# A change to a kernel

A Trainium2 kernel in raw Bass. Each change is traced through the code before it is run; then its result is given, and at the end why.

## The inputs

From the reference program:

~~~python
kernel_name = 'mk_xattn_seq_d2_seqx_r8_9d7c83'
~~~

The reference program's inputs, by name, type and shape:

~~~text
x: float32 [32, 64, 128]
ctx_768: float32 [32, 64, 96]
L0_xattn_Wq1: float32 [128, 1024]
L0_xattn_Wk1: float32 [128, 1024]
L0_xattn_Wv1: float32 [128, 1024]
L0_xattn_Wo1: float32 [1024, 128]
L0_xattn_bo1: float32 [128]
L0_xattn_Wq2: float32 [128, 1024]
L0_xattn_Wk2: float32 [96, 1024]
L0_xattn_Wv2: float32 [96, 1024]
L0_xattn_Wo2: float32 [1024, 128]
L0_xattn_bo2: float32 [128]
L0_xattn_Wp: float32 [128, 1024]
L0_xattn_bp: float32 [1024]
L0_xattn_Wf: float32 [512, 128]
L0_xattn_bf: float32 [128]
L0_xattn_g1: float32 [128]
L0_xattn_b1: float32 [128]
L0_xattn_g2: float32 [128]
L0_xattn_b2: float32 [128]
L0_xattn_g3: float32 [128]
L0_xattn_b3: float32 [128]
L1_xattn_Wq: float32 [128, 128]
L1_xattn_bq: float32 [128]
L1_xattn_Wk: float32 [96, 128]
L1_xattn_bk: float32 [128]
L1_xattn_Wv: float32 [96, 128]
L1_xattn_bv: float32 [128]
L1_xattn_Wo: float32 [128, 128]
L1_xattn_bo: float32 [128]
L1_xattn_ln_g: float32 [128]
L1_xattn_ln_b: float32 [128]
L1_xattn_W1: float32 [128, 512]
L1_xattn_b1: float32 [512]
L1_xattn_W2: float32 [512, 128]
L1_xattn_b2: float32 [128]
~~~

## The kernel

This version passes the check below. Parts that the changes do not touch are left out, as marked.

~~~python
import concourse.bass as bass
from concourse import mybir
from contextlib import ExitStack
F32 = mybir.dt.float32
F32R = mybir.dt.float32r
ACT = mybir.ActivationFunctionType
ALU = mybir.AluOpType
AX = mybir.AxisListType
B, N, D, C = 32, 64, 128, 96
H, DH = 16, 64
H1 = D // H
FF = 4 * D
EPS = 1e-5
ROWS = 128
TILES = B * N // ROWS
T = 2
GB = T * ROWS // N
GR = T * ROWS
GROUPS = TILES // T
PAIRS = H // 2
BANK = 512
SELF, CROSS, GEGLU, CROSS2, FFN = range(5)
PHASES = 5
WITH_CTX = (CROSS, CROSS2)
K_BY_DVE = (3, 4)
Z_BY_ACT = (0, 1, 2)
def copiers(kind, i):
    if kind in ("fa", "fb"):
        return 1, 1
    if kind == "wt":
        return (1, 0) if i % 2 == 0 else (0, 1)
    if kind == "k":
        return (0, 1) if i in K_BY_DVE else (1, 0)
    if kind == "z":
        return (2, 0) if i in Z_BY_ACT else (1, 1)
    if kind in ("x", "qk", "at", "up1"):
        return 1, 0
    return 0, 1
class Step:
    def __init__(self, phase, first, turn=None, turns=1):
        self.phase, self.first, self.turn, self.turns = phase, first, turn, turns
        self.parity = first % 2
    def ahead(self, k):
        if self.first + k < GROUPS:
            return Step(self.phase, self.first + k, self.turn, self.turns)
        assert self.turn is None
        return Step(self.phase + 1, self.first + k - GROUPS) if self.phase + 1 < PHASES else None
    def before(self):
        return Step(self.phase, self.first - 1, self.turn, self.turns) if self.first > 0 else None
    def at(self, scale, offset=0):
        if self.turn is None:
            return self.first * scale + offset
        return self.turn * (2 * scale) + (self.first * scale + offset)
class Counts:
    def __init__(self):
        self.total, self.value, self.uses, self.start = {}, {}, [], {}
        self.fold(SELF)
        self.x(SELF, 0)
        self.x(SELF, 1)
        self.fold(CROSS)
        self.p(SELF, 0)
        for p in range(PHASES):
            for g in range(GROUPS):
                self.group(p, g)
    def tick(self, name, key, n=1):
        self.total[name] = self.total.get(name, 0) + n
        self.value[(name, *key)] = self.total[name]
    def use(self, kind, p, g, i=0):
        self.tick("full", (kind, p, g, i))
        for name, n in zip(("act", "dve"), copiers("up1" if kind == "up" and p == FFN else kind, i)):
            self.tick(name, (kind, p, g, i), n)
        self.uses.append((kind, p, g, i))
    def fold(self, p):
        for kind, n in (("wt", 6), ("fa", 4), ("fb", 4)):
            for i in range(n):
                self.use(kind, p, 0, i)
    def x(self, p, g):
        if p != CROSS2:
            for name in ("stats", "mean", "rstd", "biased"):
                self.tick(name, (p, g))
            if p == FFN:
                self.tick("summed2", (p, g))
        self.tick("normed", (p, g))
        if p != CROSS2:
            self.tick("high", (p, g))
            self.tick("rest", (p, g))
        if p in WITH_CTX:
            self.tick(f"ctx{g % 2}", (p, g), 16)
            self.tick("ctx_turned", (p, g))
        self.use("x", p, g)
    def p(self, p, g):
        for kind, n in {SELF: [("k", 8)], CROSS: [("k", 8)], CROSS2: [("qk", 1), ("v", 1)]}.get(p, [("up", 4)]):
            for i in range(n):
                self.use(kind, p, g, i)
                if kind == "up" and p == GEGLU:
                    self.tick("gelu", (p, g, i))
        if p == CROSS2:
            for t in range(T):
                self.tick("masked", (p, g, t))
    def group(self, p, g):
        self.start[("act", p, g)] = self.total["act"]
        self.start[("dve", p, g)] = self.total["dve"]
        self.start[("uses", p, g)] = len(self.uses)
        one, two = Step(p, g).ahead(1), Step(p, g).ahead(2)
        if p in (SELF, CROSS):
            for t in range(T):
                self.softmax(p, g, t)
            if one.phase != GEGLU:
                self.p(one.phase, one.first)
            for t in range(T):
                for i in range(4):
                    self.use("z", p, g, 4 * t + i)
# ... lines 113 to 147 left out
    def softmax(self, p, g, t):
        for name in ("scores", "max", "shifted", "exp"):
            self.tick(name, (p, g, t))
        if p != CROSS2:
            for name in ("sums", "recip", "probs"):
                self.tick(name, (p, g, t))
    def turned(self, p, g, t):
        for c in range(2):
            self.tick("turned", (p, g, t, c))
        self.tick("pt_act", (p, g, t))
        if p != CROSS2:
            self.tick("pt_dve", (p, g, t))
    def finish(self, p, g):
        self.use("at", p, g)
        self.use("wo", p, g)
    def linear(self, of, step):
        v = of(step.first)
        if step.turn is None:
            return v
        per = of(step.first + 2) - v
        for n in range(1, step.turns):
            assert of(step.first + 2 * n) == v + n * per, step
        return step.turn * per + v
    def at(self, name, step, *rest, kind=None):
        head = (name,) if kind is None else (name, kind)
        tail = rest if kind is None else (rest or (0,))
        return self.linear(lambda g: self.value[(*head, step.phase, g, *tail)], step)
    def start_of(self, name, step):
        return self.linear(lambda g: self.start[(name, step.phase, g)], step)
    def bank(self, kind, step, i=0):
        return self.uses.index((kind, step.phase, step.first, i)) % 3
def attention_blocks(nc, w, out):
    cnt = Counts()
    ctx = ExitStack()
    with ctx:
        def sb(name, shape, dt=F32):
            return ctx.enter_context(nc.sbuf_tensor(name, shape, dt))
        def ps(name, shape):
            return ctx.enter_context(nc.psum_tensor(name, shape, F32))
        def sem(name):
            return ctx.enter_context(nc.semaphore(name))
# ... lines 189 to 215 left out
        kt = sb("kt", [D, GB, H, N])
# ... lines 217 to 235 left out
        BIAS = 100
        FIRST_VECTORS = {G1: "L0_xattn_g1", B1_: "L0_xattn_b1", BIAS + BO1: "L0_xattn_bo1"}
        VECTORS = {G2: "L0_xattn_g2", B2_: "L0_xattn_b2", G3: "L0_xattn_g3", B3_: "L0_xattn_b3", G4: "L1_xattn_ln_g",
# ... lines 239 to 244 left out
        full = sem("stage_full")
        act = sem("stage_copied_act")
        dve = sem("stage_copied_dve")
        scores = sem("scores")
        maxed = sem("maxed")
# ... lines 250 to 286 left out
        def row_slice(buf, step, t=0, n=1):
            return buf[:, bass.ds(step.at(T * D, t * D), n * D)]
        def each_group(eng, body, tail_ffn=2):
            for p in range(PHASES):
                lead, tail = (2 if p == CROSS2 else 0), (tail_ffn if p == FFN else 2)
                for g in range(lead):
                    body(Step(p, g))
                turns = (GROUPS - tail - lead) // 2
                with eng.Fori(0, turns) as turn:
                    body(Step(p, lead, turn, turns))
                    body(Step(p, lead + 1, turn, turns))
                for g in range(GROUPS - tail, GROUPS):
                    body(Step(p, g))
        def halves(ap):
            return ap.rearrange("p (h n) -> p h n", n=N)
        def loads_of(p):
            for key, name in zip("kqv", ("Wk", "Wq", "Wv")):
                k = C if p == CROSS and key != "q" else D
                yield key, raw[p][key][0:k, :], w[f"L0_xattn_{name}{p + 1}"]
            yield "o", raw[p]["o"].rearrange("p (a d) -> p a d", d=D), \
                w[f"L0_xattn_Wo{p + 1}"].rearrange("(a p) d -> p a d", p=128)
        def parts(kind, buf, c, e, k):
            if kind == "fa":
                return buf[0:k, 8 * c:8 * c + 8, :].rearrange("p (q e) d -> p q e d", e=2)[:, :, e, :]
            return buf[0:k, e, 4 * c:4 * c + 4, :]
        def key_copy(s, i):
            bank = stage[cnt.bank("k", s, i)]
            return (kt[:, :, 2 * i:2 * i + 2, :].rearrange("p b h n -> p h b n"),
                    bank[:, :].rearrange("p (h b n) -> p h b n", h=2, b=GB))
        def value_copy(s, i, b):
            t, e, c = i // 4, i // 2 % 2, i % 2
            bank = stage[cnt.bank("z", s, i)]
            return (zt[64 * e:64 * e + 64, 2 * t + b, 4 * c:4 * c + 4, :],
                    bank[64 * b:64 * b + 64, :].rearrange("p (a d) -> p a d", a=4))
        block = ctx.enter_context(nc.Block())
        @block.sync
        def _(sp):
            x = w["x"].rearrange("b n d -> (b n) d").rearrange("(t p) d -> p t d", p=ROWS)
            def load_rows(q):
                n = TILES // 4
                sp.dma_start(rows[:, q * n * D:(q + 1) * n * D].rearrange("p (t d) -> p t d", d=D),
                             x[:, q * n:(q + 1) * n, :]).then_inc(loaded_rows[q > 0], 16)
            def load_vector(dst, name, signal):
                if dst < BIAS:
                    v = w[name].rearrange("(c p) -> p c", p=128)
                    with nc.allow_non_contiguous_dma(reason="vectors of at most 1024 values"):
                        sp.dma_start(cols[:, dst:dst + v.shape[1]], v).then_inc(signal, 16)
                else:
                    sp.dma_start(bias[:, dst - BIAS, :], w[name][None, :].to_broadcast([128, D])).then_inc(signal, 16)
            for key, dst, s in loads_of(SELF):
                sp.dma_start(dst, s).then_inc(loaded_w[SELF][key], 16)
            load_rows(0)
            for dst, name in FIRST_VECTORS.items():
                load_vector(dst, name, loaded_first)
            for key, dst, s in loads_of(CROSS):
                sp.dma_start(dst, s).then_inc(loaded_w[CROSS][key], 16)
            for q in range(1, 4):
                load_rows(q)
            for dst, name in VECTORS.items():
                load_vector(dst, name, loaded_small)
            for dst, s in ((wp[:, :], w["L0_xattn_Wp"]), (w1[:, :], w["L1_xattn_W1"]),
                           (wf[:, :, :], w["L0_xattn_Wf"].rearrange("(a p) d -> p a d", p=128)),
                           (w2[:, :, :], w["L1_xattn_W2"].rearrange("(a p) d -> p a d", p=128)),
                           (wq1[:, :], w["L1_xattn_Wq"]), (wk1[:, :], w["L1_xattn_Wk"]),
                           (wv1[:, :], w["L1_xattn_Wv"]), (wo1[:, :], w["L1_xattn_Wo"])):
                sp.dma_start(dst, s).then_inc(loaded_ffn, 16)
            c = w["ctx_768"].rearrange("b n d -> (b n) d").rearrange("(t p) d -> p t d", p=ROWS)
            def load_ctx(step):
                sp.dma_start(ctx_in[step.parity][:, :, :],
                             c[:, bass.ds(step.at(T), T), :]).then_inc(ctx_loaded[step.parity], 16)
            for p in WITH_CTX:
                for g in range(2):
                    if p == CROSS2:
                        sp.wait_ge(ctx_turned, cnt.at("ctx_turned", Step(CROSS, GROUPS - 2 + g)))
                    load_ctx(Step(p, g))
                with sp.Fori(0, GROUPS // 2 - 1) as turn:
                    for g in range(2):
                        sp.wait_ge(ctx_turned, cnt.at("ctx_turned", Step(p, g, turn, GROUPS // 2 - 1)))
                        load_ctx(Step(p, g + 2, turn, GROUPS // 2 - 1))
            o = out.rearrange("b n d -> (b n) d").rearrange("(t p) d -> p t d", p=ROWS)
            def store(step):
                sp.wait_ge(dve, cnt.at("dve", step, kind="down"))
                sp.dma_start(o[:, bass.ds(step.at(T), T), :],
                             row_slice(rows2, step, 0, T).rearrange("p (t d) -> p t d", d=D)).then_inc(stored, 16)
            with sp.Fori(0, GROUPS // 2 - 1) as turn:
                store(Step(FFN, 0, turn, GROUPS // 2 - 1))
                store(Step(FFN, 1, turn, GROUPS // 2 - 1))
            store(Step(FFN, GROUPS - 2))
            store(Step(FFN, GROUPS - 1))
            sp.wait_ge(stored, 16 * GROUPS)
        @block.tensor
        def _(pe):
            def stage_for(kind, step, i=0):
                n = cnt.uses.index((kind, step.phase, step.first, i))
                return n, stage[n % 3]
            def wait_stage(n, group):
                if group is not None:
                    into = n - cnt.start[("uses", group.phase, group.first)]
                    if into == 2:
                        pe.wait_ge(dve, cnt.start_of("dve", group))
                    if into < 3:
                        return
# ... lines 389 to 393 left out
                if a:
                    pe.wait_ge(act, cnt.at("act", Step(p, g, turn, turns), i, kind=kind))
                if v:
                    pe.wait_ge(dve, cnt.at("dve", Step(p, g, turn, turns), i, kind=kind))
            def three(dst, weights, moving, start=True):
                (wh, wr), (mh, mr) = weights, moving
                nc.tensor.matmul(dst, wh, mh, start=start, stop=False)
                nc.tensor.matmul(dst, wh, mr, start=False, stop=False)
                return nc.tensor.matmul(dst, wr, mh, start=False, stop=True)
            def fold(p):
                s0 = Step(p, 0)
                for m, key in enumerate("kqv"):
                    k = C if p == CROSS and key != "q" else D
                    pe.wait_ge(loaded_w[p][key], 16)
                    for c in range(2):
                        n, bank = stage_for("wt", s0, 2 * m + c)
                        wait_stage(n, None)
                        for q in range(4):
                            last = nc.tensor.transpose(bank[:, q * 128:q * 128 + k],
                                                       raw[p][key][0:k, (4 * c + q) * 128:(4 * c + q + 1) * 128],
                                                       ident[0:k, 0:k])
                        last.then_inc(full, 1)
                pe.wait_ge(act, cnt.at("act", s0, 4, kind="wt"))
                pe.wait_ge(dve, cnt.at("dve", s0, 5, kind="wt"))
                k = kdim[p]
                for i in range(4):
                    c, e = divmod(i, 2)
                    n, bank = stage_for("fa", s0, i)
                    wait_stage(n, None)
                    for q in range(4):
                        last = nc.tensor.matmul(bank[0:k, q * D:(q + 1) * D],
                                                turned_w["k"][64 * e:64 * e + 64, 4 * c + q, 0:k],
                                                turned_w["q"][64 * e:64 * e + 64, 4 * c + q, :], start=True, stop=True)
                    last.then_inc(full, 1)
                pe.wait_ge(loaded_w[p]["o"], 16)
                for i in range(4):
                    c, e = divmod(i, 2)
                    n, bank = stage_for("fb", s0, i)
                    wait_stage(n, None)
                    for q in range(4):
                        last = nc.tensor.matmul(bank[0:k, q * D:(q + 1) * D],
                                                turned_w["v"][64 * e:64 * e + 64, 4 * c + q, 0:k],
                                                raw[p]["o"][64 * e:64 * e + 64, (4 * c + q) * D:(4 * c + q + 1) * D],
                                                start=True, stop=True)
                    last.then_inc(full, 1)
            def x_step(s, group):
                n, bank = stage_for("x", s)
                wait_stage(n, group)
                pe.wait_ge(normed, cnt.at("normed", s))
                if s.phase in WITH_CTX:
                    pe.wait_ge(ctx_loaded[s.parity], cnt.at(f"ctx{s.parity}", s))
                    for t in range(T):
                        last = nc.tensor.transpose(bank[0:C, GR + t * ROWS:GR + (t + 1) * ROWS],
# ... lines 447 to 450 left out
                last.then_inc(full, 1)
            def p_step(s, group):
                par = s.parity
                if s.phase != CROSS2:
                    pe.wait_ge(rest, cnt.at("rest", s))
                if s.phase in (SELF, CROSS):
                    k = kdim[s.phase]
                    if s.phase == SELF and group is None:
                        pe.wait_ge(act, cnt.at("act", Step(SELF, 0), 3, kind="fb"))
                        pe.wait_ge(dve, cnt.at("dve", Step(SELF, 0), 3, kind="fb"))
                    for i in range(8):
                        n, bank = stage_for("k", s, i)
                        wait_stage(n, group)
                        for e in range(2):
                            last = three(bank[:, e * GR:(e + 1) * GR],
                                         [m[0:k, 2 * i + e, :] for m in fold_a[s.phase]],
                                         [m[0:k, :] for m in src[par]])
                        last.then_inc(full, 1)
                elif s.phase == CROSS2:
                    n, bank = stage_for("qk", s)
                    wait_stage(n, group)
                    nc.tensor.matmul(bank[:, 0:GR], wq1[:, :], xT[par][:, :], start=True, stop=True)
                    nc.tensor.matmul(bank[:, GR:2 * GR], wk1[:, :], cT[par][:, :], start=True, stop=True)\
                        .then_inc(full, 1)
                    n, bank = stage_for("v", s)
                    wait_stage(n, group)
                    for t in range(T):
                        last = nc.tensor.matmul(bank[:, t * D:(t + 1) * D], cT[par][:, t * ROWS:(t + 1) * ROWS],
                                                wv1[:, :], start=True, stop=True)
                    last.then_inc(full, 1)
                else:
                    if s.turn is None and s.first == 0:
                        pe.wait_ge(rest_w, 1 if s.phase == GEGLU else 2)
                    for i in range(4):
                        n, bank = stage_for("up", s, i)
                        wait_stage(n, group)
                        if s.phase == GEGLU:
                            three(bank[:, 0:GR], [m[:, i * 128:(i + 1) * 128] for m in wp_s], [m[:, :] for m in src[par]])
                            last = three(bank[:, GR:2 * GR], [m[:, FF + i * 128:FF + (i + 1) * 128] for m in wp_s],
                                         [m[:, :] for m in src[par]])
                        else:
                            last = three(bank[:, 0:GR], [m[:, i * 128:(i + 1) * 128] for m in w1_s],
                                         [m[:, :] for m in src[par]])
                        last.then_inc(full, 1)
            def scores_step(s, t):
                if s.phase == CROSS2:
                    pe.wait_ge(masked, cnt.at("masked", s, t))
                stat = (qT if s.phase == CROSS2 else xT)[s.parity]
                for c in range(2):
                    for b in range(2):
                        last = nc.tensor.matmul(scp[64 * b:64 * b + 64, 2 * t + c, :],
                                                stat[:, (2 * t + b) * N:(2 * t + b + 1) * N],
                                                kt[:, 2 * t + b, 8 * c:8 * c + 8, :], start=True, stop=True)
                last.then_inc(scores, 1)
            def z_step(s, banks):
                k = kdim[s.phase]
                for i in banks:
                    t, e, c = i // 4, i // 2 % 2, i % 2
                    n, bank = stage_for("z", s, i)
                    wait_stage(n, s)
                    last = three(bank[:, :], [m[0:k, t * ROWS:(t + 1) * ROWS] for m in src[s.parity]],
                                 [m[0:k, e, 4 * c:4 * c + 4, :] for m in fold_b[s.phase]])
                    last.then_inc(full, 1)
            def turn_step(s, t):
                if s.phase == CROSS2:
                    pe.wait_ge(exped, cnt.at("exp", s, t))
                else:
                    pe.wait_ge(probs, cnt.at("probs", s, t))
                for c in range(2):
                    for q in range(4):
                        a = 4 * c + q
                        last = nc.tensor.transpose(scp[:, 2 * t + c, q * 128:(q + 1) * 128],
                                                   pr[t][:, a * 128:(a + 1) * 128], ident[:, :])
                    last.then_inc(turned, 1)
            def out_step(s, t):
                if t == 0:
                    bank, done = out0p, out0
                else:
                    n, bank = stage_for("out1", s)
                    wait_stage(n, s)
                    done = full
                pe.wait_ge(pt_act, cnt.at("pt_act", s, t))
                if s.phase != CROSS2:
                    pe.wait_ge(pt_dve, cnt.at("pt_dve", s, t))
                for a in range(PAIRS):
                    if s.phase != CROSS2 and a % 4 == 0:
                        i = 4 * t + 2 + a // 4
                        pe.wait_ge(act, cnt.at("act", s, i, kind="z"))
                        pe.wait_ge(dve, cnt.at("dve", s, i, kind="z"))
                    for b in range(2):
                        if s.phase == CROSS2:
                            v = 2 * (H1 + 1)
                            last = nc.tensor.matmul(bank[64 * b:64 * b + 64, a * v:(a + 1) * v],
                                                    pt[t][:, a, 64 * b:64 * b + 64],
                                                    vb[s.parity][:, 2 * t + b, a, :], start=True, stop=True)
                        else:
                            last = nc.tensor.matmul(bank[64 * b:64 * b + 64, 0:D], pt[t][:, a, 64 * b:64 * b + 64],
                                                    zt[:, 2 * t + b, a, :], start=(a == 0), stop=(a == PAIRS - 1))
                last.then_inc(done, 1)
            def at_step(s, group):
                n, bank = stage_for("at", s)
                wait_stage(n, group)
                pe.wait_ge(dve, cnt.at("dve", s, kind="out1"))
                for t in range(T):
                    last = nc.tensor.transpose(bank[:, t * ROWS:(t + 1) * ROWS], att[:, t, :], ident[:, :])
                last.then_inc(full, 1)
            def wo_step(s, group):
                n, bank = stage_for("wo", s)
                wait_stage(n, group)
                pe.wait_ge(act, cnt.at("act", s, kind="at"))
                for t in range(T):
                    last = nc.tensor.matmul(bank[:, t * D:(t + 1) * D], attT[:, t * ROWS:(t + 1) * ROWS],
                                            wo1[:, :], start=True, stop=True)
                last.then_inc(full, 1)
            def group(s):
                one, two = s.ahead(1), s.ahead(2)
                pe.wait_ge(act, cnt.start_of("act", s))
                pe.wait_ge(dve, cnt.start_of("dve", s) - 1)
                if s.phase in (SELF, CROSS):
                    scores_step(s, 0)
                    scores_step(s, 1)
                    if one.phase != GEGLU:
                        p_step(one, s)
                    z_step(s, (0, 1, 2))
                    turn_step(s, 0)
                    z_step(s, (3,))
                    out_step(s, 0)
                    z_step(s, (4, 5, 6))
                    turn_step(s, 1)
                    z_step(s, (7,))
                    if one.phase == GEGLU:
                        p_step(one, s)
                    x_step(two, s)
                    out_step(s, 1)
                elif s.phase == CROSS2:
                    before, last = s.before(), one.phase != CROSS2
                    if not last:
                        p_step(one, s)
                    scores_step(s, 1)
                    if before:
                        at_step(before, s)
                    turn_step(s, 0)
                    if before:
                        wo_step(before, s)
                    if not last:
                        x_step(two, s)
                    out_step(s, 0)
                    turn_step(s, 1)
                    if not last:
                        scores_step(one, 0)
                    out_step(s, 1)
                    if last:
                        x_step(two, s)
                        p_step(one, s)
                        at_step(s, s)
                        wo_step(s, s)
                else:
                    if one:
                        p_step(one, s)
                    if two:
                        x_step(two, s)
                    n, bank = stage_for("down", s)
                    wait_stage(n, s)
                    wd = wf if s.phase == GEGLU else w2
                    for t in range(T):
                        for i in range(FF // 128):
                            last = nc.tensor.matmul(bank[:, t * D:(t + 1) * D],
                                                    hid[s.parity][:, i, t * ROWS:(t + 1) * ROWS], wd[:, i, :],
                                                    start=(i == 0), stop=(i == FF // 128 - 1))
                    last.then_inc(full, 1)
                    if one and one.phase == CROSS2:
                        scores_step(one, 0)
            pe.wait_ge(made_ident, 2)
            fold(SELF)
            x_step(Step(SELF, 0), None)
            x_step(Step(SELF, 1), None)
            fold(CROSS)
            p_step(Step(SELF, 0), None)
            pe.wait_ge(loaded_ffn, 16 * 8)
            each_group(pe, group)
        @block.scalar
        def _(sc):
            def copy(dst, s):
                return nc.scalar.activation(dst, s, ACT.Copy)
            def fold(p):
                s0, k = Step(p, 0), kdim[p]
                for m, key in enumerate("kqv"):
                    kk = k if key != "q" else D
                    sc.wait_ge(full, cnt.at("full", s0, 2 * m, kind="wt"))
                    bank = stage[cnt.bank("wt", s0, 2 * m)]
                    copy(turned_w[key][:, 0:4, 0:kk],
                         bank[:, :].rearrange("p (q k) -> p q k", q=4)[:, :, 0:kk]).then_inc(act, 1)
                for kind, dst in (("fa", fold_a[p]), ("fb", fold_b[p])):
                    for i in range(4):
                        c, e = divmod(i, 2)
                        sc.wait_ge(full, cnt.at("full", s0, i, kind=kind))
                        bank = stage[cnt.bank(kind, s0, i)]
                        copy(parts(kind, dst[0], c, e, k),
                             bank[0:k, :].rearrange("p (q d) -> p q d", q=4)).then_inc(act, 1)
            def x_step(s):
                sc.wait_ge(full, cnt.at("full", s, kind="x"))
                bank = stage[cnt.bank("x", s)]
                if s.phase == CROSS2:
                    last = copy(xT[s.parity][:, :], bank[:, 0:GR])
                else:
                    g = {SELF: G1, CROSS: G2, GEGLU: G3, FFN: G4}[s.phase]
                    last = nc.scalar.activation(xT[s.parity][:, :], bank[:, 0:GR], ACT.Identity,
                                                scale=cols[:, g:g + 1], bias=cols[:, g + 1:g + 2])
                if s.phase in WITH_CTX:
                    last = copy(cT[s.parity][:, :], bank[0:C, GR:2 * GR])
                last.then_inc(act, 1)
                if s.phase == CROSS2:
                    return
                k = C if s.phase == CROSS else D
                sc.wait_ge(act, cnt.at("act", s, kind="x"))
                copy(src[s.parity][0][0:k, :], (cT if s.phase == CROSS else xT)[s.parity][:, :]).then_inc(high, 1)
            def p_step(s, which=None):
                par = s.parity
                if s.phase in (SELF, CROSS):
                    for i in which:
                        if i in K_BY_DVE:
                            continue
                        sc.wait_ge(full, cnt.at("full", s, i, kind="k"))
                        copy(*key_copy(s, i)).then_inc(act, 1)
                elif s.phase == CROSS2:
                    sc.wait_ge(full, cnt.at("full", s, kind="qk"))
                    bank = stage[cnt.bank("qk", s)]
                    nc.scalar.activation(qT[par][:, :], bank[:, 0:GR], ACT.Identity, bias=cols[:, BQ:BQ + 1])
                    nc.scalar.activation(kT[par][:, :], bank[:, GR:2 * GR], ACT.Identity,
                                         bias=cols[:, BK:BK + 1]).then_inc(act, 1)
                else:
                    for i in range(4):
                        sc.wait_ge(full, cnt.at("full", s, i, kind="up"))
                        bank = stage[cnt.bank("up", s, i)]
                        if s.phase == GEGLU:
                            if i >= 2:
                                sc.wait_ge(dve, cnt.at("dve", s, i - 2, kind="up"))
                            nc.scalar.activation(ge[i % 2][:, :], bank[:, GR:2 * GR], ACT.Gelu,
                                                 bias=cols[:, BP + 4 + i:BP + 5 + i]).then_inc(gelued, 1)
                        else:
                            nc.scalar.activation(hid[par][:, i, :], bank[:, 0:GR], ACT.Gelu,
                                                 bias=cols[:, BF1 + i:BF1 + i + 1]).then_inc(act, 1)
            def exp_step(s, t):
                sc.wait_ge(shifted, cnt.at("shifted", s, t))
                nc.scalar.activation(pr[t][:, :], pr[t][:, :], ACT.Exp, scale=scale[s.phase]).then_inc(exped, 1)
            def pt_step(s, t):
                banks = 2 if s.phase == CROSS2 else 1
                for c in range(banks):
                    sc.wait_ge(turned, cnt.at("turned", s, t, c))
                    last = copy(pt[t][:, 4 * c:4 * c + 4, :],
                                scp[:, 2 * t + c, :].rearrange("p (q n) -> p q n", q=4))
                last.then_inc(pt_act, 1)
            def z_step(s, banks):
                for i in banks:
                    sc.wait_ge(full, cnt.at("full", s, i, kind="z"))
                    for b in range(2 if i in Z_BY_ACT else 1):
                        copy(*value_copy(s, i, b)).then_inc(act, 1)
            def at_step(s):
                sc.wait_ge(full, cnt.at("full", s, kind="at"))
                copy(attT[:, :], stage[cnt.bank("at", s)][:, 0:GR]).then_inc(act, 1)
            def group(s):
                one, two = s.ahead(1), s.ahead(2)
                if s.phase in (SELF, CROSS):
                    exp_step(s, 0)
                    if one.phase == GEGLU:
                        z_step(s, (0,))
                        exp_step(s, 1)
                        z_step(s, (1, 2))
                    else:
                        p_step(one, range(3))
                        exp_step(s, 1)
                        p_step(one, range(3, 8))
                        z_step(s, (0, 1, 2))
                    pt_step(s, 0)
                    z_step(s, (3, 4, 5, 6))
                    pt_step(s, 1)
                    z_step(s, (7,))
                    if one.phase == GEGLU:
                        p_step(one)
                    x_step(two)
                elif s.phase == CROSS2:
                    before, last = s.before(), one.phase != CROSS2
                    if not last:
                        p_step(one)
                    exp_step(s, 0)
                    if before:
                        at_step(before)
                    pt_step(s, 0)
                    if not last:
                        x_step(two)
                    exp_step(s, 1)
                    pt_step(s, 1)
                    if last:
                        x_step(two)
                        p_step(one)
                        at_step(s)
                else:
                    if one:
                        p_step(one)
                    if two:
                        x_step(two)
            sc.wait_ge(made_ident, 2)
            nc.scalar.activation(seen_act[:, :], ident[:, 0:1], ACT.Exp)
            fold(SELF)
            sc.wait_ge(loaded_first, 16 * len(FIRST_VECTORS))
            x_step(Step(SELF, 0))
            x_step(Step(SELF, 1))
            fold(CROSS)
            p_step(Step(SELF, 0), range(8))
            sc.wait_ge(loaded_ffn, 16 * 8)
            copy(wp_s[0][:, :], wp[:, :]).then_inc(high_w, 1)
            copy(w1_s[0][:, :], w1[:, :]).then_inc(high_w, 1)
            sc.wait_ge(loaded_small, 16 * len(VECTORS))
            each_group(sc, group)
        @block.vector
        def _(ve):
            def fold_turn(p):
                s0, k = Step(p, 0), kdim[p]
                for m, key in enumerate("kqv"):
                    kk = k if key != "q" else D
                    ve.wait_ge(full, cnt.at("full", s0, 2 * m + 1, kind="wt"))
                    bank = stage[cnt.bank("wt", s0, 2 * m + 1)]
                    nc.vector.tensor_copy(turned_w[key][:, 4:8, 0:kk],
                                          bank[:, :].rearrange("p (q k) -> p q k", q=4)[:, :, 0:kk]).then_inc(dve, 1)
            def fold_rest(p, kind, dst):
                s0, k = Step(p, 0), kdim[p]
                for i in range(4):
                    c, e = divmod(i, 2)
                    ve.wait_ge(act, cnt.at("act", s0, i, kind=kind))
                    bank = stage[cnt.bank(kind, s0, i)]
                    nc.vector.tensor_tensor(parts(kind, dst[1], c, e, k),
                                            bank[0:k, :].rearrange("p (q d) -> p q d", q=4),
                                            parts(kind, dst[0].bitcast(F32), c, e, k), ALU.subtract).then_inc(dve, 1)
            def stats_step(s):
                buf = rows2 if s.phase == FFN else rows
                for t in range(T):
                    last = nc.vector.bn_stats(stats[s.parity][:, t, :], row_slice(buf, s, t))
                last.then_inc(stated, 1)
                ve.wait_ge(stated, cnt.at("stats", s))
                nc.vector.tensor_copy(seen[:, :], stats[s.parity][:, T - 1, 0:1])
                for t in range(T):
                    last = nc.vector.bn_aggr(mv[s.parity][:, t, :], stats[s.parity][:, t, :])
                last.then_inc(meaned, 1)
                ve.wait_ge(meaned, cnt.at("mean", s))
                nc.vector.tensor_scalar(veps[s.parity][:, :], mv[s.parity][:, :, 1], EPS, None, ALU.add)\
                    .then_inc(epsed, 1)
            def norm_step(s):
                if s.phase == CROSS2:
                    nc.vector.tensor_copy(xn[:, :, :], row_slice(rows, s, 0, T).rearrange("p (t d) -> p t d", t=T))\
                        .then_inc(normed, 1)
                    return
                ve.wait_ge(rooted, cnt.at("rstd", s))
                buf = rows2 if s.phase == FFN else rows
                for t in range(T):
                    last = nc.vector.tensor_scalar(xn[:, t, :], row_slice(buf, s, t), mv[s.parity][:, t, 0:1],
                                                   rstd[s.parity][:, t:t + 1], ALU.subtract, ALU.mult)
                last.then_inc(normed, 1)
            def p_step(s, which=range(4)):
                par = s.parity
                if s.phase in (SELF, CROSS):
                    for i in K_BY_DVE:
                        ve.wait_ge(full, cnt.at("full", s, i, kind="k"))
                        nc.vector.tensor_copy(*key_copy(s, i)).then_inc(dve, 1)
                elif s.phase == CROSS2 and which[0] == 0:
                    ve.wait_ge(full, cnt.at("full", s, kind="v"))
                    bank = stage[cnt.bank("v", s)]
                    for t in range(T):
                        for b in range(2):
                            for e in range(2):
                                h = slice(64 * b, 64 * b + 64)
                                v = bank[h, t * D:(t + 1) * D].rearrange("p (a e d) -> p a e d", e=2, d=H1)[:, :, e, :]
                                vv = bias[h, BV, :].rearrange("p (a e d) -> p a e d", e=2, d=H1)[:, :, e, :]
                                last = nc.vector.tensor_tensor(
                                    vb[par][64 * e:64 * e + 64, 2 * t + b, :, e * (H1 + 1):e * (H1 + 1) + H1],
                                    v, vv, ALU.add)
                    last.then_inc(dve, 1)
                elif s.phase == GEGLU:
                    for i in which:
                        ve.wait_ge(gelued, cnt.at("gelu", s, i))
                        bank = stage[cnt.bank("up", s, i)]
                        nc.vector.scalar_tensor_tensor(hid[par][:, i, :], bank[:, 0:GR], cols[:, BP + i:BP + i + 1],
                                                       ge[i % 2][:, :], op0=ALU.add, op1=ALU.mult).then_inc(dve, 1)
            def max_step(s, t):
                ve.wait_ge(scores, cnt.at("scores", s, t))
                sc3 = scp[:, 2 * t:2 * t + 2, :].rearrange("p c (h n) -> p (c h) n", n=N)
                nc.vector.tensor_reduce(mx[:, t, :], sc3, AX.X, ALU.max).then_inc(maxed, 1)
                ve.wait_ge(maxed, cnt.at("max", s, t))
                nc.vector.tensor_tensor(halves(pr[t][:, :]), sc3, mx[:, t, :, None].to_broadcast([ROWS, H, N]),
                                        ALU.subtract).then_inc(shifted, 1)
            def sum_step(s, t):
                ve.wait_ge(exped, cnt.at("exp", s, t))
                nc.vector.tensor_reduce(sm[:, t, :], halves(pr[t][:, :]), AX.X, ALU.add).then_inc(summed, 1)
                ve.wait_ge(summed, cnt.at("sums", s, t))
                nc.vector.reciprocal(rc[:, t, :], sm[:, t, :]).then_inc(recip, 1)
            def z_step(s, banks):
                for i in banks:
                    if i not in Z_BY_ACT:
                        ve.wait_ge(full, cnt.at("full", s, i, kind="z"))
                        nc.vector.tensor_copy(*value_copy(s, i, 1)).then_inc(dve, 1)
            def pt_step(s, t):
                ve.wait_ge(turned, cnt.at("turned", s, t, 1))
                nc.vector.tensor_copy(pt[t][:, 4:8, :],
                                      scp[:, 2 * t + 1, :].rearrange("p (q n) -> p q n", q=4)).then_inc(pt_dve, 1)
            def out_step(s, t):
                if t == 0:
                    ve.wait_ge(out0, cnt.at("out0", s))
                    bank = out0p
                else:
                    ve.wait_ge(full, cnt.at("full", s, kind="out1"))
                    bank = stage[cnt.bank("out1", s)]
                if s.phase == CROSS2:
                    o = bank[:, 0:H * (H1 + 1)].rearrange("p (h v) -> p h v", v=H1 + 1)
                    nc.vector.reciprocal(rc[:, t, :, None], o[:, :, H1:H1 + 1]).then_inc(normr, 1)
                    ve.wait_ge(normr, cnt.at("norm", s, t))
                    last = nc.vector.tensor_tensor(att[:, t, :].rearrange("p (h v) -> p h v", v=H1), o[:, :, 0:H1],
                                                   rc[:, t, :, None].to_broadcast([ROWS, H, H1]), ALU.mult)
                    if t == 1:
                        last.then_inc(dve, 1)
                else:
                    r = row_slice(rows, s, t)
                    last = nc.vector.tensor_tensor(r, bank[:, 0:D], r, ALU.add)
                    if t == 1:
                        last.then_inc(dve, 1)
            def wo_step(s):
                ve.wait_ge(full, cnt.at("full", s, kind="wo"))
                bank = stage[cnt.bank("wo", s)]
                nc.vector.tensor_tensor(row_slice(rows2, s, 0, T).rearrange("p (t d) -> p t d", t=T),
                                        bank[:, 0:GR].rearrange("p (t d) -> p t d", t=T),
                                        bias[:, None, BO3, :].to_broadcast([ROWS, T, D]), ALU.add).then_inc(dve, 1)
            def group(s):
                one, two = s.ahead(1), s.ahead(2)
                if s.phase in (SELF, CROSS):
                    stats_step(two)
                    max_step(s, 0)
                    max_step(s, 1)
                    if one.phase != GEGLU:
                        p_step(one)
                    sum_step(s, 0)
                    norm_step(two)
                    sum_step(s, 1)
                    z_step(s, (0, 1, 2))
                    pt_step(s, 0)
                    z_step(s, (3, 4))
                    out_step(s, 0)
                    z_step(s, (5, 6))
                    pt_step(s, 1)
                    z_step(s, (7,))
                    if one.phase == GEGLU:
                        p_step(one)
                    out_step(s, 1)
                elif s.phase == CROSS2:
                    before, last = s.before(), one.phase != CROSS2
                    max_step(s, 0)
                    if before:
                        out_step(before, 1)
                    if last:
                        max_step(s, 1)
                    if two.phase == FFN:
                        stats_step(two)
                    norm_step(two)
                    if not last:
                        p_step(one)
                        max_step(s, 1)
                    if before:
                        wo_step(before)
                    out_step(s, 0)
                    if last:
                        stats_step(s.ahead(3))
                        out_step(s, 1)
                        wo_step(s)
                else:
                    if s.phase == GEGLU:
                        if two.phase != CROSS2:
                            stats_step(two)
                        p_step(one, (0, 1))
                        norm_step(two)
                        p_step(one, (2, 3))
                    elif two:
                        norm_step(two)
                        if s.ahead(3):
                            stats_step(s.ahead(3))
                    ve.wait_ge(full, cnt.at("full", s, kind="down"))
                    if s.phase == GEGLU:
                        ve.wait_ge(biased, cnt.at("biased", s))
                    else:
                        ve.wait_ge(summed2, cnt.at("summed2", s))
                    bank = stage[cnt.bank("down", s)]
                    r = row_slice(rows if s.phase == GEGLU else rows2, s, 0, T)
                    nc.vector.tensor_tensor(r, bank[:, 0:GR], r, ALU.add).then_inc(dve, 1)
            fold_turn(SELF)
            ve.wait_ge(loaded_rows[0], 16)
            stats_step(Step(SELF, 0))
            stats_step(Step(SELF, 1))
            fold_rest(SELF, "fa", fold_a[SELF])
            norm_step(Step(SELF, 0))
            fold_rest(SELF, "fb", fold_b[SELF])
            ve.wait_ge(full, cnt.at("full", Step(SELF, 0), kind="x"))
            norm_step(Step(SELF, 1))
            fold_turn(CROSS)
            fold_rest(CROSS, "fa", fold_a[CROSS])
            fold_rest(CROSS, "fb", fold_b[CROSS])
            p_step(Step(SELF, 0))
            ve.wait_ge(loaded_rows[1], 48)
            ve.wait_ge(loaded_small, 16 * len(VECTORS))
            each_group(ve, group, tail_ffn=4)
        @block.gpsimd
        def _(gp):
            nc.gpsimd.memset(ident[:, :], 0.0).then_inc(made_ident, 1)
            gp.wait_ge(made_ident, 1)
            nc.gpsimd.affine_select(out=ident[:, :], in_=ident[:, :], compare_op=ALU.not_equal, fill=1.0, base=0,
                                    pattern=[[-1, 128]], channel_multiplier=1).then_inc(made_ident, 1)
            nc.gpsimd.memset(neghalf[:, :], -0.5).then_inc(made_half, 1)
            nc.gpsimd.memset(headmask[:, :], 1.0).then_inc(made_mask, 1)
            gp.wait_ge(made_mask, 1)
            nc.gpsimd.affine_select(out=headmask[:, :], in_=headmask[:, :], compare_op=ALU.is_ge, fill=0.0, base=0,
                                    pattern=[[-H1, H]], channel_multiplier=1).then_inc(made_mask, 1)
            gp.wait_ge(made_mask, 2)
            nc.gpsimd.affine_select(out=headmask[:, :], in_=headmask[:, :], compare_op=ALU.is_ge, fill=0.0, base=H1 - 1,
                                    pattern=[[H1, H]], channel_multiplier=-1).then_inc(made_mask, 1)
            for n in range(2):
                nc.gpsimd.memset(vb[n][:, :, :, :], 0.0).then_inc(made_vb, 1)
            gp.wait_ge(made_vb, 2)
            for n in range(2):
                for e in range(2):
                    one = (e + 1) * (H1 + 1) - 1
                    nc.gpsimd.memset(vb[n][64 * e:64 * e + 64, :, :, one:one + 1], 1.0).then_inc(made_vb, 1)
            def rstd_step(s):
                gp.wait_ge(epsed, cnt.at("rstd", s))
                nc.gpsimd.tensor_tensor(rstd[s.parity][:, :], veps[s.parity][:, :], neghalf[:, :], ALU.pow)\
                    .then_inc(rooted, 1)
            def bias_step(s):
                if s.phase == CROSS2:
                    return
                gp.wait_ge(normed, cnt.at("normed", s))
                buf = rows2 if s.phase == FFN else rows
                r = row_slice(buf, s, 0, T)
                r3 = r.rearrange("p (t d) -> p t d", t=T)
                b = {SELF: BO1, CROSS: BO2, GEGLU: BFF, FFN: BLAST}[s.phase]
                nc.gpsimd.tensor_tensor(r3, r3, bias[:, None, b, :].to_broadcast([ROWS, T, D]), ALU.add)\
                    .then_inc(biased, 1)
                if s.phase == FFN:
                    gp.wait_ge(biased, cnt.at("biased", s))
                    nc.gpsimd.tensor_tensor(r, r, row_slice(rows, s, 0, T), ALU.add).then_inc(summed2, 1)
            def rest_step(s):
                if s.phase == CROSS2:
                    return
                k = C if s.phase == CROSS else D
                gp.wait_ge(high, cnt.at("high", s))
                hp, rp = src[s.parity]
                nc.gpsimd.tensor_tensor(rp[0:k, :], (cT if s.phase == CROSS else xT)[s.parity][:, :],
                                        hp.bitcast(F32)[0:k, :], ALU.subtract).then_inc(rest, 1)
            def mask_step(s, group):
                gp.wait_ge(act, cnt.at("act", s, kind="qk"))
                for t in range(T):
                    if group.phase == CROSS2:
                        gp.wait_ge(scores, cnt.at("scores", group, t))
                    for b in (2 * t, 2 * t + 1):
                        last = nc.gpsimd.tensor_tensor(kt[:, b, :, :],
                                                       kT[s.parity][:, None, b * N:(b + 1) * N].to_broadcast([D, H, N]),
                                                       headmask[:, :, None].to_broadcast([D, H, N]), ALU.mult)
                    last.then_inc(masked, 1)
            def group(s):
                one, two = s.ahead(1), s.ahead(2)
                if s.phase != FFN and two.phase != CROSS2:
                    rstd_step(two)
                if s.phase in (SELF, CROSS):
                    bias_step(two)
                    for t in range(T):
                        gp.wait_ge(recip, cnt.at("recip", s, t))
                        nc.gpsimd.tensor_tensor(halves(pr[t][:, :]), halves(pr[t][:, :]),
                                                rc[:, t, :, None].to_broadcast([ROWS, H, N]), ALU.mult).then_inc(probs, 1)
                    rest_step(two)
                else:
                    if one and one.phase == CROSS2:
                        mask_step(one, s)
                    if one is None or one.phase == FFN:
                        three = s.ahead(3)
                        if three:
                            rstd_step(three)
                    if two:
                        rest_step(two)
                        bias_step(two)
            gp.wait_ge(loaded_first, 16 * len(FIRST_VECTORS))
            gp.wait_ge(made_half, 1)
            gp.wait_ge(made_mask, 3)
            gp.wait_ge(made_vb, 6)
            for g in range(2):
                rstd_step(Step(SELF, g))
            for g in range(2):
                bias_step(Step(SELF, g))
                rest_step(Step(SELF, g))
            for n, (whole, s) in enumerate(((wp, wp_s), (w1, w1_s))):
                gp.wait_ge(high_w, n + 1)
                nc.gpsimd.tensor_tensor(s[1][:, :], whole[:, :], s[0].bitcast(F32)[:, :], ALU.subtract).then_inc(rest_w, 1)
            gp.wait_ge(loaded_small, 16 * len(VECTORS))
            each_group(gp, group, tail_ffn=4)
_OUTS = [((B, N, D), "float32")]
def kernel(**inputs):
    import numpy as _np
    import concourse.bacc as _bacc
    from concourse import mybir as _mybir
    from concourse.bass_utils import run_bass_kernel_spmd as _run
    nc = _bacc.Bacc("TRN2", target_bir_lowering=False, num_devices=1)
    arrays, aps = {}, {}
    for name, value in inputs.items():
        a = _np.ascontiguousarray(value)
        arrays[f"in_{name}_dram"] = a
        aps[name] = nc.dram_tensor(f"in_{name}_dram", a.shape, _mybir.dt.from_np(a.dtype), kind="ExternalInput").ap()
    outs = [nc.dram_tensor(f"out_{i}_dram", shape, _mybir.dt.from_np(_np.dtype(dtype)), kind="ExternalOutput").ap()
            for i, (shape, dtype) in enumerate(_OUTS)]
    attention_blocks(nc, aps, outs[0])
    r = _run(nc, [arrays], core_ids=[0])
    return r.results[0]["out_0_dram"]
~~~

## The check

Each version is built for the chip and then run in the instruction-level simulator with its race detector on. The run must end, and the outputs must be finite and agree with the reference within bounds. A version can fail by a data race, a semaphore race, a deadlock, NaN or inf, wrong values, a read of memory that it has not written, or a refusal by the build. The simulator fills memory that was never written with NaN and refuses most reads of bytes that still belong to an earlier tile.

## Change 1, to the kernel above

~~~diff
--- before.py
+++ after.py
@@ -22,7 +22,7 @@
 SELF, CROSS, GEGLU, CROSS2, FFN = range(5)
 PHASES = 5
 WITH_CTX = (CROSS, CROSS2)
-K_BY_DVE = (3, 4)
+K_BY_DVE = (4, 6)
 Z_BY_ACT = (0, 1, 2)
 def copiers(kind, i):
     if kind in ("fa", "fb"):
@@ -627,6 +627,7 @@
             fold(CROSS)
             p_step(Step(SELF, 0), None)
             pe.wait_ge(loaded_ffn, 16 * 8)
+            pe.wait_ge(dve, cnt.start[("dve", SELF, 0)])
             each_group(pe, group)
         @block.scalar
         def _(sc):
@@ -717,9 +718,9 @@
                         exp_step(s, 1)
                         z_step(s, (1, 2))
                     else:
-                        p_step(one, range(3))
+                        p_step(one, range(4))
                         exp_step(s, 1)
-                        p_step(one, range(3, 8))
+                        p_step(one, range(4, 8))
                         z_step(s, (0, 1, 2))
                     pt_step(s, 0)
                     z_step(s, (3, 4, 5, 6))
@@ -883,11 +884,11 @@
                     stats_step(two)
                     max_step(s, 0)
                     max_step(s, 1)
+                    sum_step(s, 0)
                     if one.phase != GEGLU:
                         p_step(one)
-                    sum_step(s, 0)
+                    sum_step(s, 1)
                     norm_step(two)
-                    sum_step(s, 1)
                     z_step(s, (0, 1, 2))
                     pt_step(s, 0)
                     z_step(s, (3, 4))
@@ -1014,11 +1015,11 @@
                 if s.phase != FFN and two.phase != CROSS2:
                     rstd_step(two)
                 if s.phase in (SELF, CROSS):
-                    bias_step(two)
                     for t in range(T):
                         gp.wait_ge(recip, cnt.at("recip", s, t))
                         nc.gpsimd.tensor_tensor(halves(pr[t][:, :]), halves(pr[t][:, :]),
                                                 rc[:, t, :, None].to_broadcast([ROWS, H, N]), ALU.mult).then_inc(probs, 1)
+                    bias_step(two)
                     rest_step(two)
                 else:
                     if one and one.phase == CROSS2:
~~~

### Trace

1. The hunks.
 - `K_BY_DVE` becomes (4, 6): key bank 3 moves to ACT and bank 6 to DVE. It touches `kt`, the stage banks, `act` and `dve`.
 - PE gains a wait on `dve` before `each_group`.
 - ACT's key split becomes `range(4)`, then `range(4, 8)`, around `exp_step(s, 1)`.
 - DVE order becomes sum 0, keys, sum 1, norm. It touches `pr`, `sm`, `rc`, `xn`.
 - Pool's `bias_step(two)` moves behind both `probs` multiplies. It touches `rows`, `biased`, `probs`.

2. Do the counts still match? `copiers("k", i)` gives (0,1) for 4 and 6 and (1,0) for 0,1,2,3,5,7. That is six `act` and two `dve` ticks per key set, as before. ACT walks i upward and skips `K_BY_DVE`; DVE walks (4, 6). Both match `use` order. Totals per group do not change, so the `linear` assertion gets the same strides. Each of these semaphores is raised by one engine in its own order.

3. Prologue, `dve` values: fold SELF gives 3+4+4 = 11, fold CROSS makes 22, k4 makes 23, k6 makes 24, so `cnt.start[("dve", SELF, 0)]` is 24. The group head alone waits for `start_of("dve", s) - 1` = 23, which k6 need not have met. `scores_step` reads all of `kt`, including heads 12 and 13 from k6. Would it read them too early? The added `pe.wait_ge(dve, 24)` stands ahead of the first group, and DVE reaches k6 without needing any group. That closes it.

4. The same question for stage banks. The last three uses before SELF 0 are k5, k6, k7. In the group, into = 0, 1, 2 reuse those banks; `wait_stage` returns early for them. k5 and k7 are covered by the group's `act` wait, k6 by the wait for 24.

5. A middle group, g = 3. DVE's tail on `dve` is k4, k6, the z copies, then out1. The start minus one leaves only out1 outstanding, so k6 is covered before the next scores. PE ends with z7, x, out1; into = 2 takes out1's bank and waits for the full `dve` start. Part of `wait_stage` and of `Counts.group` is left out; the visible tail of `wait_stage` waits for the copiers of an earlier use.

6. Can DVE and ACT block each other? PE issues k0..k7 over three banks: k3 needs k0, k4 needs k1, k5 needs k2, k6 needs k3, k7 needs k4. ACT runs exp 0, k0, k1, k2, k3, exp 1, k5, k7. Exp 1 needs only max 1, which DVE does before sum 0. DVE's sum 0 needs exp 0, ACT's first item. DVE k4 then needs ACT k1; k6 needs ACT k3, which precedes exp 1. DVE's sum 1 needs exp 1, free by then. ACT k7 needs DVE k4. No cycle. Next, z1 needs k6 and z2 needs k7, also reachable.

7. Do key copies overwrite `kt` under scores? They wait for `full` from key matmuls issued after both score steps. The Trainium skill states that MATMULs complete in program order, so the old keys have been read. DVE and ACT write disjoint `2 * i` slices, and each key bank has one reader.

8. Pool: rstd(two), probs 0, probs 1, bias(two), rest(two). Probs needs recip 0 and 1; DVE supplies both without waiting for Pool's new work. Norm(two) needs `rooted`, raised first. Bias then waits for `normed`. DVE keys need PE, which needs `rest(one)`, finished by Pool's previous group. No cycle, in the last SELF group too, where one = CROSS 0.

9. `out_step` reads `rows` with no wait on `biased`. Is bias(two) now late? It writes the rows of group s+2, while DVE's `out_step(s)` uses group s. The out of s+2 follows `out0`, hence `probs` of s+2. Between them PE's p_step in s+1 waits for `rest(s+2)`, raised by Pool after that bias. The Trainium skill warns that Pool cores are not barriered; yet the probs instruction of s+2 completes only when all eight cores finish it, and each core has then passed its share of the bias. Closed. GEGLU waits for `biased` itself.

10. `xn` has one buffer. Norm still follows max 1 and, where present, the key copies; these wait on PE work behind the previous x transposes. `sum_step` 0 reads `pr[0]` after `exped`; `rc` of t is rewritten only after the previous out step, which needed that probs. The `summed` wait stays between reduce and reciprocal.

11. CROSS 7 has one.phase GEGLU: no keys; DVE runs sum 0, sum 1, norm, and exp 1 needs z0 first on ACT, which PE provides before `turn_step`. No cycle.

12. No fault is found. The riskiest access is PE's first read of k6's `kt` slice, closed by the added wait for 24. The forecast is a pass, with the left-out lines as the remaining risk.

Verdict before the run: it passes the check (chance of passing: 90 in 100).

### Result

The version passed the check.

## Why change 1 passed

A near version failed with a data race:

~~~text
RaceCondition: Single-core race (core 0)
READ(kt) without proper synchronization with prior op WRITE(kt) which is DVE instruction #40, but this READ is only synchronized with DVE instructions through #39.
Prior Instruction I-3923 : DVE TensorCopy wait:S[stage_full]>=37 out=[dt.float32@kt_set+768:[[4096, 128], [64, 2], [1024, 4], [1, 64]]] in=[dt.float32@stage0_set:[[512, 128], [1, 512]]]  update:S[stage_copied_dve]++1
Current Instruction I-457 :  PE Matmult out=[dt.float32@scp_set+512:[[2048, 64], [1, 512]]] in=[dt.float32@kt_set+512:[[4096, 128], [1, 512]], dt.float32@xT0_set:[[256, 128], [1, 64]]] start_tensor_calc=True stop_tensor_calc=True tile_size=(128, 64) tile_position=(0, 0) 
~~~

From that version to this one:

~~~diff
--- before.py
+++ after.py
@@ -628,4 +628,5 @@
             p_step(Step(SELF, 0), None)
             pe.wait_ge(loaded_ffn, 16 * 8)
+            pe.wait_ge(dve, cnt.start[("dve", SELF, 0)])
             each_group(pe, group)
         @block.scalar
~~~

The weakest place is the start of SELF group 0. `K_BY_DVE = (4, 6)` makes key bank 6 the last DVE copy before that group. The code's counts are 11 `dve` ticks per fold, so 22, then 23 for k4 and 24 for k6. The group head waits only for `cnt.start_of("dve", s) - 1`, which is 23. With `(3, 4)`, the last DVE key copy was k4, and PE's `wait_stage` for k7, three banks later, likely waited for it (part of that function is left out). No key bank reuses k6's bank, so that cover is gone.

The near version lacks only `pe.wait_ge(dve, cnt.start[("dve", SELF, 0)])`. Its message names the pair. The write is a DVE TensorCopy at `kt_set+768`, after `stage_full` >= 37, which is 14 + 2 + 14 + 7, so k6, heads 12 and 13. The read is I-457, a score matmul on `kt_set+512`, 512 wide, so heads 8 to 15. It was synchronized through DVE #39, while the copy is #40. The added wait for 24 orders them.

In later SELF groups the last `dve` tick is out1, so the minus one still covers k6. The deciding rule, that a read must be ordered after the write, comes from the message; the counts come from the code.

The trace in hindsight. The forecast was right. Step 3 decided it: start value 24, head wait 23, k6 closed by the added wait, the same pair the near version's message names. Recounted: 24 `dve` ticks, six ACT and two DVE key copies, five DVE z copies, eight groups. The trace did not say what had covered k4 under `(3, 4)`, namely the bank reuse by k7. Step 5 rested partly on the left-out parts of `wait_stage` and `Counts.group`. The pass settles for the simulator the doubts about deadlock in steps 6, 8 and 11 and about the late bias in step 9; the order among Pool cores on the chip was not run.

To carry over. When copies of a shared buffer are reassigned between engines, recount which copy is each engine's last before the reader's first wait, and check whether a threshold of "start - 1" or a later bank reuse still covers it, in the prologue as well as in the loop.
